# A change to a kernel

A Trainium2 kernel in Tile for eight cores. Each change is traced through the code before it is run; then its result is given, and at the end why.

## The inputs

From the reference program:

~~~python
kernel_name = 'mk_flamingo_gated_d1_seqx_r4_268c7f'
~~~

The reference program's inputs, by name, type and shape, before any split over the cores:

~~~text
x: bfloat16 [32, 128, 512]
ctx_2048: bfloat16 [32, 128, 512]
g_xattn: bfloat16 [1]
g_ffn: bfloat16 [1]
L0_xattn_q_w: bfloat16 [512, 512]
L0_xattn_q_b: bfloat16 [512]
L0_xattn_k_w: bfloat16 [512, 512]
L0_xattn_k_b: bfloat16 [512]
L0_xattn_v_w: bfloat16 [512, 512]
L0_xattn_v_b: bfloat16 [512]
L0_xattn_k_img_w: bfloat16 [512, 512]
L0_xattn_k_img_b: bfloat16 [512]
L0_xattn_v_img_w: bfloat16 [512, 512]
L0_xattn_v_img_b: bfloat16 [512]
L0_xattn_o_w: bfloat16 [512, 512]
L0_xattn_o_b: bfloat16 [512]
L0_xattn_norm_q_w: bfloat16 [512]
L0_xattn_norm_k_w: bfloat16 [512]
L0_xattn_norm_k_img_w: bfloat16 [512]
L0_ffn_gate_w: bfloat16 [512, 8]
L0_ffn_up_w: bfloat16 [512, 2048]
L0_ffn_down_w: bfloat16 [2048, 512]
L0_ffn_expert_weight: bfloat16 [512, 512]
L0_ffn_ln_gamma: bfloat16 [512]
L0_ffn_ln_beta: bfloat16 [512]
~~~

## The kernel

This version passes the check below.

~~~python
import concourse.bass as bass
import concourse.tile as tile
from concourse import mybir
from concourse.libnrt import (
    PhysicalAddress,
    get_dma_mask_from_physical,
    logical_to_physical_core_id,
)
from concourse.masks import make_identity
BF = mybir.dt.bfloat16
F32 = mybir.dt.float32
ACT = mybir.ActivationFunctionType
ALU = mybir.AluOpType
AX = mybir.AxisListType
ENG = mybir.EngineType
P = 128
D = 512
NB = 4
KC = 4
INTER = 2048
NI = INTER // P
def input_shard_spec():
    c8 = ("core_a", "core_b", "hbm")
    return {"x": (c8, None, None), "ctx_2048": (c8, None, None)}
def kernel(tc: tile.TileContext, ins: dict, outs: list) -> None:
    nc = tc.nc
    out = outs[0]
    pe, act, dve, pool, sp = nc.tensor, nc.scalar, nc.vector, nc.gpsimd, nc.sync
    with tc.tile_pool(name="const", bufs=1) as cst, tc.tile_pool(
        name="work", bufs=2
    ) as wk, tc.tile_pool(name="psum", bufs=1, space=bass.MemoryType.PSUM) as pp:
        def ps(name, tag):
            return pp.tile([P, 512], F32, tag=tag, name=name)
        def psb(name, tag):
            return pp.tile([P, 1024], BF, tag=tag, name=name)
        def ps2(name, tag):
            return pp.tile([P, 2, 512], F32, tag=tag, name=name)
        act.preload_act_table_set("natural_log_exp_and_others")
        ident = cst.tile([P, P], BF, name="ident")
        make_identity(nc, ident[:])
        ctx_s = wk.tile([P, NB, D], BF, name="ctx_s", tag="raw", bufs=4)
        x_s = cst.tile([P, NB, D], BF, name="x_s")
        wk_s = wk.tile([P, KC, D], BF, name="wk_s", tag="raw", bufs=4)
        wq_s = wk.tile([P, KC, D], BF, name="wq_s", tag="raw", bufs=4)
        wv_s = wk.tile([P, KC, D], BF, name="wv_s", tag="raw", bufs=4)
        wo_s = wk.tile([P, KC, D], BF, name="wo_s", tag="raw", bufs=4)
        we_s = cst.tile([P, KC, D], BF, name="we_s")
        up_s = cst.tile([P, KC, INTER], BF, name="up_s")
        dn_s = cst.tile([P, NI, D], BF, name="dn_s")
        gw_s = cst.tile([P, KC, 8], BF, name="gw_s")
        vec = cst.tile([20, P], BF, name="vec")
        bo_row = cst.tile([1, D], BF, name="bo_row")
        gam_b = cst.tile([P, D], BF, name="gam_b")
        bet_b = cst.tile([P, D], BF, name="bet_b")
        g_b = cst.tile([P, 2], BF, name="g_b")
        def wview(w):
            return w[:, :].rearrange("(k p) c -> p k c", p=P)
        def ldvec(q, i, n):
            q.dma_start(
                out=vec[4 * i : 4 * i + 4, :],
                in_=ins["L0_xattn_" + n][:].rearrange("(k p) -> k p", p=P),
            )
        xv = ins["x"][:, :, :].rearrange("b p c -> p b c")
        cxv = ins["ctx_2048"][:, :, :].rearrange("b p c -> p b c")
        wkv = wview(ins["L0_xattn_k_img_w"])
        sp.dma_start(out=ctx_s[:, 0:2], in_=cxv[:, 0:2])
        act.dma_start(out=wk_s[:, 0:2], in_=wkv[:, 0:2])
        sp.dma_start(out=ctx_s[:, 2:4], in_=cxv[:, 2:4])
        act.dma_start(out=wk_s[:, 2:4], in_=wkv[:, 2:4])
        ldvec(sp, 0, "q_b")
        ldvec(act, 1, "k_img_b")
        ldvec(sp, 2, "norm_q_w")
        ldvec(act, 3, "norm_k_img_w")
        ldvec(sp, 4, "v_img_b")
        sp.dma_start(out=x_s[:, 0:2], in_=xv[:, 0:2])
        sp.dma_start(out=x_s[:, 2:4], in_=xv[:, 2:4])
        sp.dma_start(out=wq_s[:], in_=wview(ins["L0_xattn_q_w"]))
        sp.dma_start(out=g_b[:, 0:1], in_=ins["g_xattn"][:].partition_broadcast(P))
        sp.dma_start(out=g_b[:, 1:2], in_=ins["g_ffn"][:].partition_broadcast(P))
        sp.dma_start(out=wv_s[:], in_=wview(ins["L0_xattn_v_img_w"]))
        sp.dma_start(out=bo_row[:], in_=ins["L0_xattn_o_b"][:].unsqueeze(0))
        sp.dma_start(out=wo_s[:], in_=wview(ins["L0_xattn_o_w"]))
        sp.dma_start(out=gam_b[:], in_=ins["L0_ffn_ln_gamma"][:].partition_broadcast(P))
        sp.dma_start(out=bet_b[:], in_=ins["L0_ffn_ln_beta"][:].partition_broadcast(P))
        upv = ins["L0_ffn_up_w"][:, :].rearrange("(k p) i -> p k i", p=P)
        for h in range(2):
            sp.dma_start(out=up_s[:, 2 * h : 2 * h + 2], in_=upv[:, 2 * h : 2 * h + 2])
        sp.dma_start(out=gw_s[:], in_=wview(ins["L0_ffn_gate_w"]))
        sp.dma_start(out=we_s[:], in_=wview(ins["L0_ffn_expert_weight"]))
        dnv = wview(ins["L0_ffn_down_w"])
        for h in range(2):
            sp.dma_start(out=dn_s[:, 8 * h : 8 * h + 8], in_=dnv[:, 8 * h : 8 * h + 8])
        onesms = cst.tile([P, P], BF, name="onesms")
        dve.memset(onesms[:], 1.0 / D)
        ones32 = cst.tile([P, 32], BF, name="ones32")
        dve.memset(ones32[:], 1.0)
        ones_row = cst.tile([1, P], BF, name="ones_row")
        dve.memset(ones_row[:], 1.0)
        eps5 = cst.tile([P, 1], F32, name="eps5")
        dve.memset(eps5[:], 1e-5)
        eps6 = cst.tile([P, 1], F32, name="eps6")
        dve.memset(eps6[:], 1e-6)
        selc = cst.tile([P, 4], F32, name="selc")
        dve.tensor_reduce(
            out=selc[:], in_=ident[:].rearrange("p (j t) -> p t j", t=32)[:, 0:4, :], axis=AX.X, op=ALU.add
        )
        sel = cst.tile([P, 4, P], BF, name="sel")
        for g in range(4):
            dve.tensor_copy(out=sel[:, g, :], in_=selc[:, g : g + 1].to_broadcast([P, P]))
        mneg = [cst.tile([P, 4, 32], BF, name=f"mneg{b}") for b in range(NB)]
        for b in range(NB):
            dve.memset(mneg[b][:], 0.0)
        tg = cst.tile([P, 2], F32, name="tg")
        tge = cst.tile([P, 2], F32, name="tge")
        cv = cst.tile([P, 20], F32, name="cv")
        bq, bk, nq, nk, bv = (cv[:, 4 * i : 4 * i + 4] for i in range(5))
        wprod = cst.tile([P, 4], F32, name="wprod")
        wbk = cst.tile([P, 4], F32, name="wbk")
        bvrep = cst.tile([P, KC, P], BF, name="bvrep")
        def evac(eng, o, i):
            if eng is act:
                act.copy(out=o, in_=i)
            else:
                eng.tensor_copy(out=o, in_=i)
        def TR(dst, src, k2, tag, eng):
            t = psb("tp", tag)
            for kk in range(2):
                for r in range(4):
                    k = 2 * k2 + kk
                    pe.transpose(
                        out=t[:, kk * 512 + r * P : kk * 512 + (r + 1) * P],
                        in_=src[:, r, k * P : (k + 1) * P],
                        identity=ident[:],
                    )
            evac(eng, dst[:, 2 * k2 : 2 * k2 + 2, :], t[:].rearrange("p (a b) -> p a b", a=2))
        def stats(src, mv):
            st = wk.tile([P, 6], F32, name="bnst", tag="bnst", bufs=4)
            dve.bn_stats(out=st[:], in_=src)
            dve.bn_aggr(out=mv, in_=st[:])
        def rsqrt(o, i, eps, tag):
            t = wk.tile(list(i.shape), F32, name="lnt", tag=tag, bufs=1)
            act.activation(out=t[:], in_=i, func=ACT.Ln, bias=eps)
            act.activation(out=o, in_=t[:], func=ACT.Exp, scale=-0.5)
        def wkt(name):
            return wk.tile([P, KC, D], BF, name=name, tag="T", bufs=4)
        ctxT, wkT, xnT, wqT = wkt("ctxT"), wkt("wkT"), wkt("xnT"), wkt("wqT")
        kT = cst.tile([P, 4, D], BF, name="kT")
        qT = cst.tile([P, 4, D], BF, name="qT")
        class Proj:
            def __init__(self, nm, wT, rhsT, bias, ev_scale, ev_bias, dstT, mstag):
                self.nm, self.wT, self.rhsT, self.bias = nm, wT, rhsT, bias
                self.ev_scale, self.ev_bias, self.dstT, self.mstag = ev_scale, ev_bias, dstT, mstag
                self.pre = wk.tile([P, 4, D], BF, name=nm + "pre", tag="qkpre", bufs=2)
                self.sq = {}
                self.bank = {}
            def mm(self, ob):
                if ob % 2 == 0:
                    self.bank[ob // 2] = ps2(self.nm + "p", ("s", "st")[ob // 2])
                pq = self.bank[ob // 2][:, ob % 2, :]
                for k in range(KC):
                    pe.matmul(
                        pq, self.wT[:, k, ob * P : (ob + 1) * P], self.rhsT[:, k, :],
                        start=(k == 0), stop=(k == KC - 1),
                    )
                sq = self.sq[ob] = wk.tile([P, D], BF, name=self.nm + "sq", tag="qksq", bufs=3)
                act.activation(out=sq[:], in_=pq, func=ACT.Square, bias=self.bias[:, ob : ob + 1])
                if self.ev_scale is None:
                    act.activation(
                        out=self.pre[:, ob, :], in_=pq, func=ACT.Identity, bias=self.ev_bias[:, ob : ob + 1]
                    )
                else:
                    act.activation(
                        out=self.pre[:, ob, :], in_=pq, func=ACT.Identity, bias=self.ev_bias[:, ob : ob + 1],
                        scale=self.ev_scale[:, ob : ob + 1],
                    )
            def ms(self, ob):
                if ob == 0:
                    self.pms = ps(self.nm + "ms", self.mstag)
                pe.matmul(self.pms[:], onesms[:], self.sq[ob][:], start=(ob == 0), stop=(ob == 3))
            def fin(self):
                self.r = wk.tile([P, D], BF, name=self.nm + "r", tag="qkr")
                rsqrt(self.r[:], self.pms[:], eps6[:], "lnqk")
            def mul(self, ob):
                dve.tensor_tensor(out=self.dstT[:, ob, :], in0=self.pre[:, ob, :], in1=self.r[:], op=ALU.mult)
        with tc.manual_schedule(engines={ENG.PE, ENG.DVE, ENG.Activation}):
            TR(ctxT, ctx_s, 0, "t", dve)
            TR(ctxT, ctx_s, 1, "po", act)
            TR(wkT, wk_s, 0, "ps", dve)
            TR(wkT, wk_s, 1, "m", act)
            pvec = psb("pvec", "t")
            pe.transpose(out=pvec[:, 0:20], in_=vec[:], identity=ident[0:20, 0:20])
            dve.tensor_copy(out=cv[:], in_=pvec[:, 0:20])
            dve.scalar_tensor_tensor(
                out=wprod[:], in0=nq, scalar=float(32 ** -0.5), in1=nk, op0=ALU.mult, op1=ALU.mult
            )
            dve.tensor_tensor(out=wbk[:], in0=wprod[:], in1=bk, op=ALU.mult)
            mv1 = cst.tile([P, NB, 2], F32, name="mv1")
            rs1 = cst.tile([P, NB], F32, name="rs1")
            xn = cst.tile([P, NB, D], BF, name="xn")
            K = Proj("k", wkT, ctxT, bk, wprod, wbk, kT, "po")
            Q = Proj("q", wqT, xnT, bq, None, bq, qT, "po")
            K.mm(0)
            for b in range(NB):
                stats(x_s[:, b, :], mv1[:, b, :])
            nm1 = cst.tile([P, NB], F32, name="nm1")
            dve.tensor_scalar(out=nm1[:], in0=mv1[:, :, 0], scalar1=-1.0, scalar2=None, op0=ALU.mult)
            K.mm(1)
            rsqrt(rs1[:], mv1[:, :, 1], eps5[:], "lns")
            for b in range(NB):
                pool.tensor_scalar(
                    out=xn[:, b, :], in0=x_s[:, b, :], scalar1=nm1[:, b : b + 1], scalar2=rs1[:, b : b + 1],
                    op0=ALU.add, op1=ALU.mult,
                )
            K.ms(0)
            K.mm(2)
            K.ms(1)
            TR(wqT, wq_s, 0, "ps", dve)
            K.mm(3)
            K.ms(2)
            TR(wqT, wq_s, 1, "m", dve)
            TR(xnT, xn, 0, "t", dve)
            K.ms(3)
            TR(xnT, xn, 1, "ps", dve)
            Q.mm(0)
            K.fin()
            for ob in range(4):
                K.mul(ob)
            Q.mm(1)
            Q.ms(0)
            Q.mm(2)
            Q.ms(1)
            wvT = wkt("wvT")
            TR(wvT, wv_s, 0, "t", dve)
            Q.mm(3)
            Q.ms(2)
            TR(wvT, wv_s, 1, "m", dve)
            Q.ms(3)
            V = cst.tile([P, NB, D], BF, name="V")
            def VP(b, tag, eng):
                pv = ps("pv", tag)
                for k in range(KC):
                    pe.matmul(
                        pv[:], ctxT[:, k, b * P : (b + 1) * P], wvT[:, k, :], start=(k == 0), stop=(k == KC - 1)
                    )
                evac(eng, V[:, b, :], pv[:])
            Q.fin()
            for ob in range(4):
                Q.mul(ob)
            VP(0, "ps", act)
            VP(1, "t", act)
            act.activation(out=tge[:], in_=g_b[:], func=ACT.Exp, scale=2.0)
            dve.tensor_scalar(out=tge[:], in0=tge[:], scalar1=1.0, scalar2=None, op0=ALU.add)
            dve.reciprocal(out=tge[:], in_=tge[:])
            dve.tensor_scalar(out=tg[:], in0=tge[:], scalar1=-2.0, scalar2=1.0, op0=ALU.mult, op1=ALU.add)
            for k in range(KC):
                pool.tensor_copy(out=bvrep[:, k, :], in_=bv[:, k : k + 1].to_broadcast([P, P]))
            woT = wkt("woT")
            brep = cst.tile([P, D], F32, name="brep")
            gam2 = cst.tile([P, D], BF, name="gam2")
            bet2 = cst.tile([P, D], BF, name="bet2")
            x1b = cst.tile([P, NB, D], F32, name="x1b")
            xn2T = cst.tile([P, KC, D], BF, name="xn2T")
            st_ = {}
            def S(u):
                b, jp = divmod(u, 2)
                bs = slice(b * P, (b + 1) * P)
                s = st_["s", u] = ps2("s", "s")
                for g in range(4):
                    for jj in range(2):
                        j = 2 * jp + jj
                        rows = slice(32 * j, 32 * j + 32)
                        pe.matmul(
                            s[:, jj, g * P : (g + 1) * P], qT[rows, g, bs], kT[rows, g, bs],
                            start=True, stop=True, tile_position=(32 * j, 0),
                        )
            def MX(u):
                b, jp = divmod(u, 2)
                dve.tensor_reduce(
                    out=mneg[b][:, 2 * jp : 2 * jp + 2, 0:4],
                    in_=st_["s", u][:].rearrange("p a (g k) -> p a g k", g=4),
                    axis=AX.X, op=ALU.max, negate=True,
                )
            def M(u):
                b, jp = divmod(u, 2)
                rows = slice(64 * jp, 64 * jp + 64)
                pm = psb("pm", "t")
                pe.transpose(
                    out=pm[:, 0:P], in_=mneg[b][:].rearrange("p j t -> p (j t)"), identity=ident[:]
                )
                mT = st_["mT", u] = wk.tile([P, P], BF, name="mT", tag="mT")
                act.copy(out=mT[rows, :], in_=pm[rows, 0:P])
            def ST(u):
                b, jp = divmod(u, 2)
                bs = slice(b * P, (b + 1) * P)
                if jp == 0:
                    st_["PT", b] = wk.tile([P, 4, D], BF, name="PT", tag="qkpre", bufs=2)
                st = ps2("st", "st")
                mT = st_["mT", u]
                for g in range(4):
                    for jj in range(2):
                        j = 2 * jp + jj
                        rows = slice(32 * j, 32 * j + 32)
                        pe.matmul(
                            st[:, jj, g * P : (g + 1) * P], kT[rows, g, bs], qT[rows, g, bs],
                            start=True, stop=False, tile_position=(32 * j, 0),
                        )
                    for jj in range(2):
                        j = 2 * jp + jj
                        rows = slice(32 * j, 32 * j + 32)
                        pe.matmul(
                            st[:, jj, g * P : (g + 1) * P], sel[rows, g, :], mT[rows, :],
                            start=False, stop=True, tile_position=(32 * j, 0),
                        )
                act.activation(out=st_["PT", b][:, 2 * jp : 2 * jp + 2, :], in_=st[:], func=ACT.Exp)
            def PV(u):
                b, jp = divmod(u, 2)
                if jp == 0:
                    st_["psm", b] = ps("psm", "ps")
                    st_["po", b] = ps("po", "po")
                psm, po, PT = st_["psm", b], st_["po", b], st_["PT", b]
                for jj in range(2):
                    j = 2 * jp + jj
                    rows = slice(32 * j, 32 * j + 32)
                    pe.matmul(psm[rows, :], ones32[:], PT[:, j, :], start=True, stop=True, tile_position=(0, 32 * j))
                for g in range(4):
                    for jj in range(2):
                        j = 2 * jp + jj
                        h = 4 * g + j
                        rows = slice(32 * j, 32 * j + 32)
                        pe.matmul(
                            po[rows, g * P : (g + 1) * P], V[:, b, h * 32 : h * 32 + 32],
                            PT[:, j, g * P : (g + 1) * P], start=True, stop=True, tile_position=(0, 32 * j),
                        )
            def N1(b):
                rsum = st_["rsum", b] = wk.tile([P, D], F32, name="rsum", tag="rsum")
                act.activation(out=rsum[:], in_=st_["psm", b][:], func=ACT.Ln)
                act.activation(out=rsum[:], in_=rsum[:], func=ACT.Exp, scale=-1.0)
                xb = st_["xb", b] = wk.tile([P, D], F32, name="xb", tag="xb")
                pool.tensor_tensor(out=xb[:], in0=x_s[:, b, :], in1=brep[:], op=ALU.add)
            def N2(b):
                aT = st_["aT", b] = wk.tile([P, D], BF, name="aT", tag="aT")
                dve.tensor_tensor(out=aT[:], in0=st_["po", b][:], in1=st_["rsum", b][:], op=ALU.mult)
            def O(b):
                pout = st_["pout", b] = ps("pout", "m")
                aT = st_["aT", b]
                for g in range(4):
                    pe.matmul(pout[:], aT[:, g * P : (g + 1) * P], woT[:, g, :], start=(g == 0), stop=(g == 3))
            def X1(b):
                x1 = st_["x1", b] = wk.tile([P, D], F32, name="x1", tag="x1")
                dve.scalar_tensor_tensor(
                    out=x1[:], in0=st_["pout", b][:], scalar=tg[:, 0:1], in1=st_["xb", b][:],
                    op0=ALU.mult, op1=ALU.add,
                )
                mv = wk.tile([P, 2], F32, name="mv2", tag="mv2")
                nm = wk.tile([P, 1], F32, name="nm2", tag="nm2")
                rs = wk.tile([P, 1], F32, name="rs2", tag="rs2")
                stats(x1[:], mv[:])
                dve.tensor_scalar(out=nm[:], in0=mv[:, 0:1], scalar1=-1.0, scalar2=None, op0=ALU.mult)
                rsqrt(rs[:], mv[:, 1:2], eps5[:], "lnx")
                xn2 = st_["xn2", b] = wk.tile([P, D], BF, name="xn2", tag="xn2")
                pool.tensor_scalar(
                    out=xn2[:], in0=x1[:], scalar1=nm[:], scalar2=rs[:], op0=ALU.add, op1=ALU.mult
                )
                pool.tensor_tensor(out=x1b[:, b, :], in0=x1[:], in1=bet2[:], op=ALU.add)
            def X2(b, eng, tag="t"):
                xn2 = st_["xn2", b]
                t = psb("tp2", tag)
                for k in range(KC):
                    pe.transpose(out=t[:, k * P : (k + 1) * P], in_=xn2[:, k * P : (k + 1) * P], identity=ident[:])
                evac(eng, xn2T[:, :, b * P : (b + 1) * P], t[:, 0:512].rearrange("p (k q) -> p k q", k=KC))
            fin = cst.tile([P, NB, D], BF, name="fin")
            recv = cst.tile([P, NB, 7, D], BF, name="recv")
            hT = cst.tile([P, NI, D], BF, name="hT")
            sc = cst.tile([P, NB], F32, name="sc")
            def UP(half, i0, n, tag):
                hs = slice(half * 256, half * 256 + 256)
                ph = pp.tile([P, n, 256], F32, tag=tag, name="ph")
                for ii in range(n):
                    i = i0 + ii
                    for k in range(KC):
                        pe.matmul(
                            ph[:, ii, :], up_s[:, k, i * P : (i + 1) * P], xn2T[:, k, hs],
                            start=(k == 0), stop=(k == KC - 1),
                        )
                rl = wk.tile([P, n, 256], BF, name="rl", tag="rl", bufs=2)
                act.activation(out=rl[:], in_=ph[:], func=ACT.Relu)
                dve.tensor_tensor(out=hT[:, i0 : i0 + n, hs], in0=rl[:], in1=rl[:], op=ALU.mult)
            def GE(b, tg1, tg2):
                bs = slice(b * P, (b + 1) * P)
                pg = ps("pg", tg1)
                for k in range(KC):
                    pe.matmul(pg[:, 0:8], xn2T[:, k, bs], gw_s[:, k, :], start=(k == 0), stop=(k == KC - 1))
                m8 = wk.tile([P, 8], F32, name="m8", tag="m8")
                dve.max(out=m8[:], in_=pg[:, 0:8])
                dve.tensor_tensor(out=sc[:, b : b + 1], in0=m8[:, 0:1], in1=m8[:, 1:2], op=ALU.add)
                py = ps("py", tg2)
                for k in range(KC):
                    pe.matmul(py[:], xn2T[:, k, bs], we_s[:, k, :], start=(k == 0), stop=(k == KC - 1))
                ysb = st_["ysb", b] = wk.tile([P, D], F32, name="ysb", tag="ysb")
                act.activation(out=ysb[:], in_=py[:], func=ACT.Copy, scale=sc[:, b : b + 1])
            def DN(b, tag):
                bs = slice(b * P, (b + 1) * P)
                pd = st_["pd", b] = ps("pd", tag)
                for i in range(NI):
                    pe.matmul(pd[:], hT[:, i, bs], dn_s[:, i, :], start=(i == 0), stop=(i == NI - 1))
            def FIN(b):
                y = wk.tile([P, D], F32, name="y", tag="y")
                dve.tensor_tensor(out=y[:], in0=st_["pd", b][:], in1=st_["ysb", b][:], op=ALU.add)
                mv = wk.tile([P, 2], F32, name="mv3", tag="mv3")
                rs = wk.tile([P, 1], F32, name="rs3", tag="rs3")
                stats(y[:], mv[:])
                rsqrt(rs[:], mv[:, 1:2], eps5[:], "lny")
                dve.scalar_tensor_tensor(
                    out=y[:], in0=y[:], scalar=mv[:, 0:1], in1=gam2[:], op0=ALU.subtract, op1=ALU.mult
                )
                dve.scalar_tensor_tensor(
                    out=fin[:, b, :], in0=y[:], scalar=rs[:], in1=x1b[:, b, :], op0=ALU.mult, op1=ALU.add
                )
            S(0)
            MX(0)
            TR(woT, wo_s, 0, "m", act)
            M(0)
            S(1)
            MX(1)
            TR(woT, wo_s, 1, "po", act)
            ST(0)
            pbias = ps("pbias", "m")
            for k in range(KC):
                pe.matmul(pbias[:], bvrep[:, k, :], woT[:, k, :], start=(k == 0), stop=False)
            pe.matmul(pbias[:], ones_row[:], bo_row[:], start=False, stop=True)
            act.activation(out=brep[:], in_=pbias[:], func=ACT.Copy, scale=tg[:, 0:1])
            pool.tensor_scalar(
                out=gam2[:], in0=gam_b[:], scalar1=tg[:, 1:2], scalar2=1.0, op0=ALU.mult, op1=ALU.mult
            )
            pool.tensor_scalar(
                out=bet2[:], in0=bet_b[:], scalar1=tg[:, 1:2], scalar2=1.0, op0=ALU.mult, op1=ALU.mult
            )
            M(1)
            S(2)
            MX(2)
            VP(2, "m", dve)
            ST(1)
            PV(0)
            M(2)
            S(3)
            MX(3)
            VP(3, "m", dve)
            PV(1)
            ST(2)
            N1(0)
            M(3)
            S(4)
            N2(0)
            MX(4)
            ST(3)
            PV(2)
            O(0)
            X1(0)
            M(4)
            S(5)
            MX(5)
            PV(3)
            ST(4)
            N1(1)
            X2(0, dve)
            M(5)
            S(6)
            N2(1)
            MX(6)
            ST(5)
            PV(4)
            O(1)
            X1(1)
            M(6)
            S(7)
            MX(7)
            PV(5)
            ST(6)
            N1(2)
            X2(1, dve)
            M(7)
            N2(2)
            UP(0, 0, 4, "s")
            ST(7)
            PV(6)
            O(2)
            X1(2)
            UP(0, 4, 2, "t")
            PV(7)
            N1(3)
            UP(0, 6, 4, "st")
            N2(3)
            X2(2, dve)
            O(3)
            X1(3)
            UP(0, 10, 4, "s")
            UP(0, 14, 2, "m")
            X2(3, dve)
            GE(0, "t", "po")
            DN(0, "ps")
            GE(1, "t", "m")
            FIN(0)
            DN(1, "po")
            UP(1, 0, 4, "s")
            FIN(1)
            UP(1, 4, 4, "st")
            UP(1, 8, 4, "s")
            UP(1, 12, 4, "st")
            GE(2, "t", "m")
            GE(3, "t", "ps")
            DN(2, "po")
            FIN(2)
            DN(3, "s")
            FIN(3)
        outv = out[:, :, :].rearrange("(r b) p c -> p b r c", r=8)
        with tc.collective(replica_groups=[list(range(8))], shared_outs=[recv[:]], sems=NB) as cc:
            for b in range(NB):
                for arm in tc.SwitchCoreId([ENG.Pool, ENG.SP], n=128):
                    base = arm.logical - arm.logical % 8
                    rank = arm.logical % 8
                    phys = [logical_to_physical_core_id(base + r) for r in range(8)]
                    tgt = PhysicalAddress.from_phys(phys[0])
                    if rank == 0:
                        if b == 0:
                            cc.wait_entry_barrier(synchronizes=[])
                        inc = sum(bin(get_dma_mask_from_physical(phys[r], phys[0])).count("1") for r in range(1, 8))
                        cc.wait_inc(cc.sems[b], inc, acquire=[recv[:, b]])
                        sp.dma_start(out=outv[:, b, 0, :], in_=fin[:, b, :])
                        sp.dma_start(out=outv[:, b, 1:8, :], in_=recv[:, b])
                    else:
                        mask = get_dma_mask_from_physical(phys[rank], phys[0])
                        cc.remote_dma(
                            recv[:, b, rank - 1, :], fin[:, b, :], remote_sem=cc.sems[b],
                            dma_engine_mask=mask, pid=tgt.pnc, routing_id=tgt.rid,
                        )
~~~

## The check

Each version is built for the chip and then run in the instruction-level simulator with its race detector on. The run must end, and the outputs must be finite and agree with the reference within bounds. A version can fail by a data race, a semaphore race, a deadlock, NaN or inf, wrong values, a read of memory that it has not written, or a refusal by the build. The simulator fills memory that was never written with NaN and refuses most reads of bytes that still belong to an earlier tile. Tile gives a tile its slot at its first write; tiles of one tag take their slots in the order in which the code first writes them, while other ready work may be reordered; a deadlock over slots is found when the kernel is built. The race detector takes semaphore waits and drains, with what follows from them, as order. Queue order serves between TensorE's matmuls and transposes, except in the row-tile case below; on another engine it does not order a compute instruction's write after an earlier compute instruction's read, whatever the distance. It also counts as data races, when nothing orders them, two engines on one PSUM bank and 32-partition quadrant, reads included; two matmuls from different row tiles of one tiling mode into one bank and quadrant; and two Pool instructions in which different Q7 cores both read or both write the same 16 partitions, the cores being counted from each operand's start partition. A wait on an engine's compute instruction covers its earlier compute instructions. Most reads of SBUF or PSUM bytes last written under another tensor's name are refused, padding included.

## Change 1, to the kernel above

~~~diff
--- before.py
+++ after.py
@@ -65,21 +65,21 @@
         wkv = wview(ins["L0_xattn_k_img_w"])
         sp.dma_start(out=ctx_s[:, 0:2], in_=cxv[:, 0:2])
         act.dma_start(out=wk_s[:, 0:2], in_=wkv[:, 0:2])
-        sp.dma_start(out=ctx_s[:, 2:4], in_=cxv[:, 2:4])
-        act.dma_start(out=wk_s[:, 2:4], in_=wkv[:, 2:4])
+        sp.dma_start(out=wk_s[:, 2:4], in_=wkv[:, 2:4])
+        act.dma_start(out=x_s[:, 0:2], in_=xv[:, 0:2])
         ldvec(sp, 0, "q_b")
         ldvec(act, 1, "k_img_b")
         ldvec(sp, 2, "norm_q_w")
         ldvec(act, 3, "norm_k_img_w")
         ldvec(sp, 4, "v_img_b")
-        sp.dma_start(out=x_s[:, 0:2], in_=xv[:, 0:2])
+        sp.dma_start(out=wq_s[:], in_=wview(ins["L0_xattn_q_w"]))
+        sp.dma_start(out=wv_s[:], in_=wview(ins["L0_xattn_v_img_w"]))
+        sp.dma_start(out=ctx_s[:, 2:4], in_=cxv[:, 2:4])
         sp.dma_start(out=x_s[:, 2:4], in_=xv[:, 2:4])
-        sp.dma_start(out=wq_s[:], in_=wview(ins["L0_xattn_q_w"]))
+        sp.dma_start(out=wo_s[:], in_=wview(ins["L0_xattn_o_w"]))
         sp.dma_start(out=g_b[:, 0:1], in_=ins["g_xattn"][:].partition_broadcast(P))
         sp.dma_start(out=g_b[:, 1:2], in_=ins["g_ffn"][:].partition_broadcast(P))
-        sp.dma_start(out=wv_s[:], in_=wview(ins["L0_xattn_v_img_w"]))
         sp.dma_start(out=bo_row[:], in_=ins["L0_xattn_o_b"][:].unsqueeze(0))
-        sp.dma_start(out=wo_s[:], in_=wview(ins["L0_xattn_o_w"]))
         sp.dma_start(out=gam_b[:], in_=ins["L0_ffn_ln_gamma"][:].partition_broadcast(P))
         sp.dma_start(out=bet_b[:], in_=ins["L0_ffn_ln_beta"][:].partition_broadcast(P))
         upv = ins["L0_ffn_up_w"][:, :].rearrange("(k p) i -> p k i", p=P)
@@ -133,6 +133,16 @@
                         identity=ident[:],
                     )
             evac(eng, dst[:, 2 * k2 : 2 * k2 + 2, :], t[:].rearrange("p (a b) -> p a b", a=2))
+        def TRh(dst, src, h, tag, eng):
+            t = psb("tp", tag)
+            for k in range(KC):
+                for r in range(2):
+                    pe.transpose(
+                        out=t[:, k * 256 + r * P : k * 256 + (r + 1) * P],
+                        in_=src[:, 2 * h + r, k * P : (k + 1) * P],
+                        identity=ident[:],
+                    )
+            evac(eng, dst[:, :, h * 256 : h * 256 + 256], t[:].rearrange("p (a b) -> p a b", a=KC))
         def stats(src, mv):
             st = wk.tile([P, 6], F32, name="bnst", tag="bnst", bufs=4)
             dve.bn_stats(out=st[:], in_=src)
@@ -147,46 +157,50 @@
         kT = cst.tile([P, 4, D], BF, name="kT")
         qT = cst.tile([P, 4, D], BF, name="qT")
         class Proj:
-            def __init__(self, nm, wT, rhsT, bias, ev_scale, ev_bias, dstT, mstag):
+            def __init__(self, nm, h, wT, rhsT, bias, ev_scale, ev_bias, dstT):
                 self.nm, self.wT, self.rhsT, self.bias = nm, wT, rhsT, bias
-                self.ev_scale, self.ev_bias, self.dstT, self.mstag = ev_scale, ev_bias, dstT, mstag
-                self.pre = wk.tile([P, 4, D], BF, name=nm + "pre", tag="qkpre", bufs=2)
-                self.sq = {}
-                self.bank = {}
-            def mm(self, ob):
-                if ob % 2 == 0:
-                    self.bank[ob // 2] = ps2(self.nm + "p", ("s", "st")[ob // 2])
-                pq = self.bank[ob // 2][:, ob % 2, :]
-                for k in range(KC):
-                    pe.matmul(
-                        pq, self.wT[:, k, ob * P : (ob + 1) * P], self.rhsT[:, k, :],
-                        start=(k == 0), stop=(k == KC - 1),
-                    )
-                sq = self.sq[ob] = wk.tile([P, D], BF, name=self.nm + "sq", tag="qksq", bufs=3)
-                act.activation(out=sq[:], in_=pq, func=ACT.Square, bias=self.bias[:, ob : ob + 1])
-                if self.ev_scale is None:
-                    act.activation(
-                        out=self.pre[:, ob, :], in_=pq, func=ACT.Identity, bias=self.ev_bias[:, ob : ob + 1]
-                    )
-                else:
-                    act.activation(
-                        out=self.pre[:, ob, :], in_=pq, func=ACT.Identity, bias=self.ev_bias[:, ob : ob + 1],
-                        scale=self.ev_scale[:, ob : ob + 1],
-                    )
-            def ms(self, ob):
-                if ob == 0:
-                    self.pms = ps(self.nm + "ms", self.mstag)
-                pe.matmul(self.pms[:], onesms[:], self.sq[ob][:], start=(ob == 0), stop=(ob == 3))
-            def fin(self):
-                self.r = wk.tile([P, D], BF, name=self.nm + "r", tag="qkr")
-                rsqrt(self.r[:], self.pms[:], eps6[:], "lnqk")
-            def mul(self, ob):
-                dve.tensor_tensor(out=self.dstT[:, ob, :], in0=self.pre[:, ob, :], in1=self.r[:], op=ALU.mult)
+                self.ev_scale, self.ev_bias, self.dstT = ev_scale, ev_bias, dstT
+                self.hs = slice(h * 256, h * 256 + 256)
+                self.pre = wk.tile([P, 4, 256], BF, name=nm + "pre", tag="qkpre", bufs=3)
+                self.sq = wk.tile([P, 4, 256], BF, name=nm + "sq", tag="qksq", bufs=2)
+            def mm(self, c, tag):
+                pq = ps(self.nm + "p", tag)
+                for oo in range(2):
+                    ob = 2 * c + oo
+                    for k in range(KC):
+                        pe.matmul(
+                            pq[:, oo * 256 : oo * 256 + 256], self.wT[:, k, ob * P : (ob + 1) * P],
+                            self.rhsT[:, k, self.hs], start=(k == 0), stop=(k == KC - 1),
+                        )
+                for oo in range(2):
+                    ob = 2 * c + oo
+                    src = pq[:, oo * 256 : oo * 256 + 256]
+                    act.activation(out=self.sq[:, ob, :], in_=src, func=ACT.Square, bias=self.bias[:, ob : ob + 1])
+                    if self.ev_scale is None:
+                        dve.tensor_scalar(
+                            out=self.pre[:, ob, :], in0=src, scalar1=self.ev_bias[:, ob : ob + 1], scalar2=None,
+                            op0=ALU.add,
+                        )
+                    else:
+                        dve.tensor_scalar(
+                            out=self.pre[:, ob, :], in0=src, scalar1=self.ev_scale[:, ob : ob + 1],
+                            scalar2=self.ev_bias[:, ob : ob + 1], op0=ALU.mult, op1=ALU.add,
+                        )
+            def ms(self, tag):
+                pms = ps(self.nm + "ms", tag)
+                for ob in range(4):
+                    pe.matmul(pms[:, 0:256], onesms[:], self.sq[:, ob, :], start=(ob == 0), stop=(ob == 3))
+                self.r = wk.tile([P, 256], BF, name=self.nm + "r", tag="qkr")
+                rsqrt(self.r[:], pms[:, 0:256], eps6[:], "lnqk")
+            def mul(self):
+                dve.tensor_tensor(
+                    out=self.dstT[:, :, self.hs], in0=self.pre[:],
+                    in1=self.r[:].unsqueeze(1).to_broadcast([P, 4, 256]), op=ALU.mult,
+                )
         with tc.manual_schedule(engines={ENG.PE, ENG.DVE, ENG.Activation}):
-            TR(ctxT, ctx_s, 0, "t", dve)
-            TR(ctxT, ctx_s, 1, "po", act)
-            TR(wkT, wk_s, 0, "ps", dve)
-            TR(wkT, wk_s, 1, "m", act)
+            TRh(ctxT, ctx_s, 0, "t", dve)
+            TR(wkT, wk_s, 0, "m", dve)
+            TR(wkT, wk_s, 1, "po", act)
             pvec = psb("pvec", "t")
             pe.transpose(out=pvec[:, 0:20], in_=vec[:], identity=ident[0:20, 0:20])
             dve.tensor_copy(out=cv[:], in_=pvec[:, 0:20])
@@ -195,46 +209,38 @@
             )
             dve.tensor_tensor(out=wbk[:], in0=wprod[:], in1=bk, op=ALU.mult)
             mv1 = cst.tile([P, NB, 2], F32, name="mv1")
+            nm1 = cst.tile([P, NB], F32, name="nm1")
             rs1 = cst.tile([P, NB], F32, name="rs1")
             xn = cst.tile([P, NB, D], BF, name="xn")
-            K = Proj("k", wkT, ctxT, bk, wprod, wbk, kT, "po")
-            Q = Proj("q", wqT, xnT, bq, None, bq, qT, "po")
-            K.mm(0)
-            for b in range(NB):
-                stats(x_s[:, b, :], mv1[:, b, :])
-            nm1 = cst.tile([P, NB], F32, name="nm1")
-            dve.tensor_scalar(out=nm1[:], in0=mv1[:, :, 0], scalar1=-1.0, scalar2=None, op0=ALU.mult)
-            K.mm(1)
-            rsqrt(rs1[:], mv1[:, :, 1], eps5[:], "lns")
-            for b in range(NB):
-                pool.tensor_scalar(
-                    out=xn[:, b, :], in0=x_s[:, b, :], scalar1=nm1[:, b : b + 1], scalar2=rs1[:, b : b + 1],
-                    op0=ALU.add, op1=ALU.mult,
-                )
-            K.ms(0)
-            K.mm(2)
-            K.ms(1)
-            TR(wqT, wq_s, 0, "ps", dve)
-            K.mm(3)
-            K.ms(2)
-            TR(wqT, wq_s, 1, "m", dve)
-            TR(xnT, xn, 0, "t", dve)
-            K.ms(3)
-            TR(xnT, xn, 1, "ps", dve)
-            Q.mm(0)
-            K.fin()
-            for ob in range(4):
-                K.mul(ob)
-            Q.mm(1)
-            Q.ms(0)
-            Q.mm(2)
-            Q.ms(1)
+            def LN1(h):
+                hb = slice(2 * h, 2 * h + 2)
+                for b in (2 * h, 2 * h + 1):
+                    stats(x_s[:, b, :], mv1[:, b, :])
+                dve.tensor_scalar(
+                    out=nm1[:, hb], in0=mv1[:, hb, 0], scalar1=-1.0, scalar2=None, op0=ALU.mult
+                )
+                rsqrt(rs1[:, hb], mv1[:, hb, 1], eps5[:], "lns")
+                for b in (2 * h, 2 * h + 1):
+                    pool.tensor_scalar(
+                        out=xn[:, b, :], in0=x_s[:, b, :], scalar1=nm1[:, b : b + 1], scalar2=rs1[:, b : b + 1],
+                        op0=ALU.add, op1=ALU.mult,
+                    )
+            K0 = Proj("k", 0, wkT, ctxT, bk, wprod, wbk, kT)
+            Q0 = Proj("q", 0, wqT, xnT, bq, None, bq, qT)
+            LN1(0)
+            K0.mm(0, "s")
+            K0.mm(1, "st")
+            TR(wqT, wq_s, 0, "m", act)
+            TR(wqT, wq_s, 1, "po", dve)
+            K0.ms("ps")
+            TRh(xnT, xn, 0, "t", dve)
+            K0.mul()
             wvT = wkt("wvT")
-            TR(wvT, wv_s, 0, "t", dve)
-            Q.mm(3)
-            Q.ms(2)
-            TR(wvT, wv_s, 1, "m", dve)
-            Q.ms(3)
+            TR(wvT, wv_s, 0, "m", act)
+            Q0.mm(0, "s")
+            Q0.mm(1, "st")
+            TR(wvT, wv_s, 1, "po", dve)
+            Q0.ms("ps")
             V = cst.tile([P, NB, D], BF, name="V")
             def VP(b, tag, eng):
                 pv = ps("pv", tag)
@@ -243,17 +249,11 @@
                         pv[:], ctxT[:, k, b * P : (b + 1) * P], wvT[:, k, :], start=(k == 0), stop=(k == KC - 1)
                     )
                 evac(eng, V[:, b, :], pv[:])
-            Q.fin()
-            for ob in range(4):
-                Q.mul(ob)
-            VP(0, "ps", act)
-            VP(1, "t", act)
-            act.activation(out=tge[:], in_=g_b[:], func=ACT.Exp, scale=2.0)
-            dve.tensor_scalar(out=tge[:], in0=tge[:], scalar1=1.0, scalar2=None, op0=ALU.add)
-            dve.reciprocal(out=tge[:], in_=tge[:])
-            dve.tensor_scalar(out=tg[:], in0=tge[:], scalar1=-2.0, scalar2=1.0, op0=ALU.mult, op1=ALU.add)
-            for k in range(KC):
-                pool.tensor_copy(out=bvrep[:, k, :], in_=bv[:, k : k + 1].to_broadcast([P, P]))
+            VP(0, "m", act)
+            Q0.mul()
+            LN1(1)
+            K1 = Proj("k", 1, wkT, ctxT, bk, wprod, wbk, kT)
+            Q1 = Proj("q", 1, wqT, xnT, bq, None, bq, qT)
             woT = wkt("woT")
             brep = cst.tile([P, D], F32, name="brep")
             gam2 = cst.tile([P, D], BF, name="gam2")
@@ -293,7 +293,7 @@
                 b, jp = divmod(u, 2)
                 bs = slice(b * P, (b + 1) * P)
                 if jp == 0:
-                    st_["PT", b] = wk.tile([P, 4, D], BF, name="PT", tag="qkpre", bufs=2)
+                    st_["PT", b] = wk.tile([P, 4, D], BF, name="PT", tag="PT")
                 st = ps2("st", "st")
                 mT = st_["mT", u]
                 for g in range(4):
@@ -372,37 +372,42 @@
             recv = cst.tile([P, NB, 7, D], BF, name="recv")
             hT = cst.tile([P, NI, D], BF, name="hT")
             sc = cst.tile([P, NB], F32, name="sc")
-            def UP(half, i0, n, tag):
-                hs = slice(half * 256, half * 256 + 256)
-                ph = pp.tile([P, n, 256], F32, tag=tag, name="ph")
+            def UP(b, i0, n, tag):
+                bs = slice(b * P, (b + 1) * P)
+                ph = pp.tile([P, n, P], F32, tag=tag, name="ph")
                 for ii in range(n):
                     i = i0 + ii
                     for k in range(KC):
                         pe.matmul(
-                            ph[:, ii, :], up_s[:, k, i * P : (i + 1) * P], xn2T[:, k, hs],
+                            ph[:, ii, :], up_s[:, k, i * P : (i + 1) * P], xn2T[:, k, bs],
                             start=(k == 0), stop=(k == KC - 1),
                         )
-                rl = wk.tile([P, n, 256], BF, name="rl", tag="rl", bufs=2)
+                rl = wk.tile([P, n, P], BF, name="rl", tag="rl", bufs=2)
                 act.activation(out=rl[:], in_=ph[:], func=ACT.Relu)
-                dve.tensor_tensor(out=hT[:, i0 : i0 + n, hs], in0=rl[:], in1=rl[:], op=ALU.mult)
-            def GE(b, tg1, tg2):
+                dve.tensor_tensor(out=hT[:, i0 : i0 + n, bs], in0=rl[:], in1=rl[:], op=ALU.mult)
+            def GA(b, tag):
                 bs = slice(b * P, (b + 1) * P)
-                pg = ps("pg", tg1)
+                pg = ps("pg", tag)
                 for k in range(KC):
                     pe.matmul(pg[:, 0:8], xn2T[:, k, bs], gw_s[:, k, :], start=(k == 0), stop=(k == KC - 1))
                 m8 = wk.tile([P, 8], F32, name="m8", tag="m8")
                 dve.max(out=m8[:], in_=pg[:, 0:8])
                 dve.tensor_tensor(out=sc[:, b : b + 1], in0=m8[:, 0:1], in1=m8[:, 1:2], op=ALU.add)
-                py = ps("py", tg2)
+            def EX(b, tag):
+                bs = slice(b * P, (b + 1) * P)
+                py = ps("py", tag)
                 for k in range(KC):
                     pe.matmul(py[:], xn2T[:, k, bs], we_s[:, k, :], start=(k == 0), stop=(k == KC - 1))
-                ysb = st_["ysb", b] = wk.tile([P, D], F32, name="ysb", tag="ysb")
+                ysb = st_["ysb", b] = wk.tile([P, D], BF, name="ysb", tag="ysb", bufs=4)
                 act.activation(out=ysb[:], in_=py[:], func=ACT.Copy, scale=sc[:, b : b + 1])
-            def DN(b, tag):
+            def DN(b, tag, i0, n):
                 bs = slice(b * P, (b + 1) * P)
-                pd = st_["pd", b] = ps("pd", tag)
-                for i in range(NI):
-                    pe.matmul(pd[:], hT[:, i, bs], dn_s[:, i, :], start=(i == 0), stop=(i == NI - 1))
+                if i0 == 0:
+                    st_["pd", b] = ps("pd", tag)
+                for i in range(i0, i0 + n):
+                    pe.matmul(
+                        st_["pd", b][:], hT[:, i, bs], dn_s[:, i, :], start=(i == 0), stop=(i == NI - 1)
+                    )
             def FIN(b):
                 y = wk.tile([P, D], F32, name="y", tag="y")
                 dve.tensor_tensor(out=y[:], in0=st_["pd", b][:], in1=st_["ysb", b][:], op=ALU.add)
@@ -416,101 +421,152 @@
                 dve.scalar_tensor_tensor(
                     out=fin[:, b, :], in0=y[:], scalar=rs[:], in1=x1b[:, b, :], op0=ALU.mult, op1=ALU.add
                 )
+            def PB():
+                act.activation(out=tge[:], in_=g_b[:], func=ACT.Exp, scale=2.0)
+                dve.tensor_scalar(out=tge[:], in0=tge[:], scalar1=1.0, scalar2=None, op0=ALU.add)
+                dve.reciprocal(out=tge[:], in_=tge[:])
+                dve.tensor_scalar(out=tg[:], in0=tge[:], scalar1=-2.0, scalar2=1.0, op0=ALU.mult, op1=ALU.add)
+                pbias = ps("pbias", "m")
+                for k in range(KC):
+                    pe.matmul(pbias[:], bvrep[:, k, :], woT[:, k, :], start=(k == 0), stop=False)
+                pe.matmul(pbias[:], ones_row[:], bo_row[:], start=False, stop=True)
+                act.activation(out=brep[:], in_=pbias[:], func=ACT.Copy, scale=tg[:, 0:1])
+                pool.tensor_scalar(
+                    out=gam2[:], in0=gam_b[:], scalar1=tg[:, 1:2], scalar2=1.0, op0=ALU.mult, op1=ALU.mult
+                )
+                pool.tensor_scalar(
+                    out=bet2[:], in0=bet_b[:], scalar1=tg[:, 1:2], scalar2=1.0, op0=ALU.mult, op1=ALU.mult
+                )
+            for k in range(KC):
+                pool.tensor_copy(out=bvrep[:, k, :], in_=bv[:, k : k + 1].to_broadcast([P, P]))
+            def k1ms():
+                K1.ms("t")
+                K1.mul()
+            def q1ms():
+                Q1.ms("t")
+                Q1.mul()
+            fillers = [
+                lambda: TRh(ctxT, ctx_s, 1, "t", dve),
+                lambda: VP(1, "m", act),
+                lambda: K1.mm(0, "m"),
+                lambda: TRh(xnT, xn, 1, "t", act),
+                lambda: K1.mm(1, "m"),
+                lambda: TR(woT, wo_s, 0, "t", act),
+                lambda: Q1.mm(0, "m"),
+                k1ms,
+                lambda: TR(woT, wo_s, 1, "t", dve),
+                lambda: Q1.mm(1, "m"),
+                PB,
+                q1ms,
+                lambda: VP(2, "m", act),
+                lambda: VP(3, "m", act),
+            ]
+            def F(n=1):
+                for _ in range(n):
+                    if fillers:
+                        fillers.pop(0)()
             S(0)
             MX(0)
-            TR(woT, wo_s, 0, "m", act)
+            F(3)
             M(0)
             S(1)
             MX(1)
-            TR(woT, wo_s, 1, "po", act)
+            F()
             ST(0)
-            pbias = ps("pbias", "m")
-            for k in range(KC):
-                pe.matmul(pbias[:], bvrep[:, k, :], woT[:, k, :], start=(k == 0), stop=False)
-            pe.matmul(pbias[:], ones_row[:], bo_row[:], start=False, stop=True)
-            act.activation(out=brep[:], in_=pbias[:], func=ACT.Copy, scale=tg[:, 0:1])
-            pool.tensor_scalar(
-                out=gam2[:], in0=gam_b[:], scalar1=tg[:, 1:2], scalar2=1.0, op0=ALU.mult, op1=ALU.mult
-            )
-            pool.tensor_scalar(
-                out=bet2[:], in0=bet_b[:], scalar1=tg[:, 1:2], scalar2=1.0, op0=ALU.mult, op1=ALU.mult
-            )
+            F(2)
             M(1)
             S(2)
             MX(2)
-            VP(2, "m", dve)
+            F()
             ST(1)
+            F()
             PV(0)
+            F()
             M(2)
             S(3)
             MX(3)
-            VP(3, "m", dve)
+            F()
+            ST(2)
             PV(1)
-            ST(2)
             N1(0)
+            N2(0)
+            F(2)
             M(3)
             S(4)
-            N2(0)
             MX(4)
-            ST(3)
-            PV(2)
             O(0)
             X1(0)
+            ST(3)
+            F()
+            PV(2)
             M(4)
             S(5)
             MX(5)
+            F()
+            ST(4)
             PV(3)
-            ST(4)
             N1(1)
+            N2(1)
             X2(0, dve)
+            UPc = [lambda b=b, c=c: UP(b, 4 * c, 4, "m") for b in range(2) for c in range(4)]
+            UPc[0]()
             M(5)
             S(6)
-            N2(1)
             MX(6)
-            ST(5)
-            PV(4)
             O(1)
             X1(1)
+            ST(5)
+            UPc[1]()
+            PV(4)
             M(6)
             S(7)
             MX(7)
+            GA(0, "t")
+            UPc[2]()
+            ST(6)
+            UPc[3]()
             PV(5)
-            ST(6)
             N1(2)
+            N2(2)
             X2(1, dve)
+            EX(0, "m")
             M(7)
-            N2(2)
-            UP(0, 0, 4, "s")
-            ST(7)
-            PV(6)
+            UP(1, 0, 4, "s")
             O(2)
             X1(2)
-            UP(0, 4, 2, "t")
+            ST(7)
+            GA(1, "t")
+            UP(1, 4, 4, "s")
+            PV(6)
+            UP(1, 8, 4, "m")
             PV(7)
             N1(3)
-            UP(0, 6, 4, "st")
             N2(3)
+            UP(1, 12, 4, "s")
             X2(2, dve)
+            EX(1, "st")
             O(3)
             X1(3)
-            UP(0, 10, 4, "s")
-            UP(0, 14, 2, "m")
+            DN(0, "ps", 0, 16)
+            FIN(0)
+            UP(2, 0, 4, "s")
             X2(3, dve)
-            GE(0, "t", "po")
-            DN(0, "ps")
-            GE(1, "t", "m")
-            FIN(0)
-            DN(1, "po")
-            UP(1, 0, 4, "s")
+            UP(2, 4, 4, "st")
+            UP(2, 8, 4, "m")
+            UP(2, 12, 4, "s")
+            DN(1, "po", 0, 16)
             FIN(1)
-            UP(1, 4, 4, "st")
-            UP(1, 8, 4, "s")
-            UP(1, 12, 4, "st")
-            GE(2, "t", "m")
-            GE(3, "t", "ps")
-            DN(2, "po")
+            GA(2, "t")
+            UP(3, 0, 4, "m")
+            UP(3, 4, 4, "st")
+            EX(2, "s")
+            GA(3, "t")
+            UP(3, 8, 4, "m")
+            UP(3, 12, 4, "st")
+            EX(3, "s")
+            DN(2, "ps", 0, 16)
             FIN(2)
-            DN(3, "s")
+            DN(3, "po", 0, 16)
             FIN(3)
         outv = out[:, :, :].rearrange("(r b) p c -> p b r c", r=8)
         with tc.collective(replica_groups=[list(range(8))], shared_outs=[recv[:]], sems=NB) as cc:
~~~

### Trace

1. Hunks in diff order.
 - Loads: `wk_s[:, 2:4]` moves to SP and `x_s[:, 0:2]` to the Activation queue. `wq_s`, `wv_s`, `ctx_s[:, 2:4]`, `x_s[:, 2:4]`, `wo_s` are reordered. Tag "raw", 4 slots.
 - `TRh`: transposes one half of the batch columns into a 2 KiB bf16 PSUM tile.
 - `Proj`: halves of 256 columns; "qkpre" has 3 slots, "qksq" 2; the evacuation moves partly to VectorE.
 - Prologue: `LN1(h)`, K0/Q0 at once, K1/Q1 later. `wvT` is built after K0 and around Q0.
 - `VP(0)` uses "m". `tg` and the bias block move into `PB`; `bvrep` moves later.
 - `PT` gets its own tag.
 - `UP` per batch, `GE` split into `GA`/`EX`, `ysb` bf16 with 4 slots, `DN` with a range.
 - `fillers`, `F`, and a new main sequence.

2. Tag "raw". First writes run ctx_s, wk_s, wq_s, wv_s, then wo_s as the fifth tile on 4 slots. Can wo_s get a slot? `TR(wkT, wk_s, 0, "m", dve)` and `TR(wkT, wk_s, 1, "po", act)` are the last reads of wk_s and stand at the start of PE's order. As data they need only ident and wk_s, whose loads precede that of wo_s. The slot of wk_s is therefore released, and `ctx_s[:, 2:4]` is issued on SP ahead of wo_s.

3. PSUM of `TRh` and `Proj.mm`. In `TRh`, k = 0, r = 0 writes columns 0..127 and k = 3, r = 1 writes 896..1023 of the 1024-column tile, all within one 2 KiB bank. The evacuation views it as [P, 4, 256] and matches `dst[:, :, h*256 : h*256+256]`. In `mm`, oo = 0 finishes its four matmuls before oo = 1 starts at column 256. The Trainium skill's PSUM page says a starting matmul clears written-bits and leaves the data, so the completed first group survives. Activation and VectorE both read the bank, but the Vector/Tile bank tracking orders two engines on one bank of one tensor.

4. Tags "qkpre" and "qksq". First writes run K0, Q0, K1, Q1. K1.sq takes the slot of K0.sq, freed by `K0.ms("ps")`; Q1.sq takes that of Q0, freed by `Q0.ms("ps")`. Q1.pre needs K0.pre, freed by `K0.mul()`. All of these releases precede the new writes in program order.

5. Tag "T": `wk.tile([P, KC, D], BF, name=name, tag="T", bufs=4)` lies outside the changed lines, so four slots remain. First writes in the new order:
 - ctxT by `TRh(ctxT, ctx_s, 0, "t", dve)`;
 - wkT by `TR(wkT, wk_s, 0, "m", dve)`;
 - wqT by `TR(wqT, wq_s, 0, "m", act)`;
 - xnT by `TRh(xnT, xn, 0, "t", dve)`;
 - wvT by `TR(wvT, wv_s, 0, "m", act)`, the fifth.
 Which of the first four is finished when wvT needs its slot?

6. Last readers in the new code:
 - ctxT: `VP(3, "m", act)`, the last filler.
 - wkT: `K1.mm(1, "m")`, filler 5, since K1 is `Proj("k", 1, wkT, ...)`.
 - wqT and xnT: `Q1.mm(1, "m")`, filler 10.
 None precedes wvT. The earliest possible release is wkT's, after `K1.mm(1)`. In the old code K.mm(3) stood before `TR(wvT, wv_s, 0, "t", dve)`, so wkT had been released. Splitting K into halves removed that.

7. Can `K1.mm(1)` run ahead of the wait? PE, VectorE and Activation are under `tc.manual_schedule`, so their order is that of the code. On Activation, the copy into wvT waits for a slot, and every later Activation instruction is behind it, including the squares of K1. On PE, `VP(0, "m", act)` reads wvT and stands before the S(0) and F(3) that lead to K1. Thus the copy into wvT waits for wkT's release, the release waits for `K1.mm(1)`, and `K1.mm(1)` waits behind `VP(0)`, which needs wvT. That is a closed cycle on every schedule. Another slot cannot serve, since the other three tiles are released later still.

8. Does the later `woT` matter? It is the sixth tile and would need a second slot at filler 6, when only wkT could have been freed; that one already belongs to wvT. The next releases come from Q1.mm(1), filler 10. `woT`'s first half is filler 6, so PE could be held at `M(1)`, whose PSUM tile also has the tag "t" and which stands ahead of filler 10, with Activation's copy of filler 6 blocking. A second cycle of the same kind exists.

9. Fillers. The counts are 3+1+2+1+1+1+1+2+1+1 = 14, equal to the list. Before `N1(0)` ten have run, indices 0 to 9. `PB` is index 10 and runs in the `F(2)` after `N2(0)`. `N1(0)` contains `in1=brep[:]`, and the only writer of brep is the `act.activation(out=brep[:] ...)` in PB. So the read of brep for b = 0 precedes its first write in the code. The old code wrote brep before `N1(0)`. This is a second independent fault: unwritten bytes, if execution reached it.

10. Remaining places. UP(0) uses `UPc[0]` to `UPc[3]`, covering i0 = 0, 4, 8, 12; UP(1) to UP(3) are complete too, each before its DN. `GA(b)` precedes `EX(b)` for every b, so sc is written. x_s[:, 2:4] is loaded before `LN1(1)`. tg is written in PB before `X1(0)`.

11. Ranking. The slot cycle on "T" is certain, needs no data, and belongs to the build, where a slot deadlock is found. The early read of brep would be caught when it is executed, or perhaps when an unplaced tile is read during building; the printed lines do not settle the latter. The forecast is a deadlock over the slots of "T", with an unwritten read of brep as the next candidate.

Verdict before the run: it deadlocks (chance of passing: 2 in 100).

### Result

The version deadlocked.

~~~text
concourse.bass_interp.DeadlockException: Deadlock detected!
Tile wvT_309 (needed by I-319, InstTensorCopy from kernel.py::122) is waiting for a slot of tag 'T' of pool 'work' (bufs=4); all of that tag's slots are held by ctxT_180, wkT_181, wqT_183, xnT_182.
If the tiles on a line above must be live at the same time, raise bufs= for their tag or give some of them another tag.
Core 0, ins I-329, InstActivation from kernel.py::178 deadlocked waiting for instruction I-319, InstTensorCopy from kernel.py::122 to start in instruction I-329
Core 0, ins I-330, InstTensorScalarPtr from kernel.py::180 deadlocked waiting for instruction I-329, InstActivation from kernel.py::178 to complete in instruction I-330
Core 0, ins I-331, InstActivation from kernel.py::178 deadlocked waiting for instruction I-330, InstTensorScalarPtr from kernel.py::180 to complete in instruction I-331
Core 0, ins I-331, InstActivation from kernel.py::178 deadlocked waiting for instruction I-329, InstActivation from kernel.py::178 to start in instruction I-331
Core 0, ins I-332, InstTensorScalarPtr from kernel.py::180 deadlocked waiting for instruction I-331, InstActivation from kernel.py::178 to complete in instruction I-332
Core 0, ins I-332, InstTensorScalarPtr from kernel.py::180 deadlocked waiting for instruction I-330, InstTensorScalarPtr from kernel.py::180 to start in instruction I-332
Core 0, ins I-342, InstActivation from kernel.py::178 deadlocked waiting for instruction I-331, InstActivation from kernel.py::178 to start in instruction I-342
Core 0, ins I-343, InstTensorScalarPtr from kernel.py::180 deadlocked waiting for instruction I-332, InstTensorScalarPtr from kernel.py::180 to start in instruction I-343
Core 0, ins I-344, InstActivation from kernel.py:
~~~

## Trying a fix

Steps 5 to 7 found it: wvT_309, needed by I-319, waits on tag 'T' (bufs=4) held by ctxT_180, wkT_181, wqT_183, xnT_182; I-329 waits behind it; the message is cut. The "raw" slot of wq_s is free in time. PB moves ahead of N1(0), step 9's fault.

~~~diff
--- before.py
+++ after.py
@@ -236,5 +236,5 @@
             TRh(xnT, xn, 0, "t", dve)
             K0.mul()
-            wvT = wkt("wvT")
+            wvT = wk.tile([P, KC, D], BF, name="wvT", tag="raw", bufs=4)
             TR(wvT, wv_s, 0, "m", act)
             Q0.mm(0, "s")
@@ -456,6 +456,6 @@
                 k1ms,
                 lambda: TR(woT, wo_s, 1, "t", dve),
+                PB,
                 lambda: Q1.mm(1, "m"),
-                PB,
                 q1ms,
                 lambda: VP(2, "m", act),
~~~

In "raw", wo_s follows wk_s and wvT follows wq_s, whose last read precedes wvT's first write. In "T", woT follows wkT after K1.mm(1). PB becomes filler 9, after both halves of woT and before N1(0). No slot is added: a fifth "T" slot would cost 4096 bytes per partition, and the tiles already sum to about 207 of 208 KiB. That tight total and the untested second half of the sequence are the risks left. Chance of passing: 83 in 100.

The patched version passed the check.

The run confirms that the two edits together pass the check; neither was tested alone, and the patched version was not run on a chip. The patch cures the fault and keeps the whole change. wvT's first write now waits for the release of a "raw" slot, that of wq_s, in place of one of "T". "PB becomes filler 9" counts from 0; it is the tenth to run. Moving `N1(0)` and `N2(0)` behind their `F(2)` would also put brep's write first.

## Why change 1 failed

The rule, from the message and from the way in which Tile hands out slots: a tile's first write needs a slot that is unused, or one whose last use can finish without that write. A last use that stands later in the code serves only if neither the order of the engines nor the data holds it behind the write. Otherwise the last use can move ahead, the tag can get more `bufs`, or the tile another tag. Before the change the whole-width `K.mm(3)`, the last reader of wkT, stood ahead of the first `TR(wvT, ...)`.

On a chip. The build stops while the instructions are being ordered, so no program exists and nothing reaches a chip.

The trace in hindsight. Steps 5 to 7 decided it: five first writes on four slots, the last readers, and the order of the engines.

Steps 4 and 8 hold as well. In step 4, K0, Q0 and K1 fill the three "qkpre" slots, Q1.pre takes the one that `K0.mul()` has freed, and the two "qksq" slots suffice. In step 8, woT is safe in the patched version because wvT no longer competes for the slot of wkT.

Step 9's second fault, `N1(0)` reading brep before `PB` writes it, never came to a run of its own. The patched version has it mended by the order of two fillers.

To carry over. When work under a manual schedule is split or reordered, list for each tag the last reader of every tile in the new order, and compare the tiles still live at each first write with `bufs`. Where they fill the tag, ask whether one of those last readers can run while the write waits.
